# A change to a kernel

A Trainium2 kernel in raw Bass. Each change is traced through the code before it is run; then its result is given, and at the end why.

## The kernel

This version passes the check below. Parts that the changes do not touch are left out, as marked.

~~~python
from contextlib import ExitStack
import concourse.bass as bass
from concourse import mybir
F32 = mybir.dt.float32
F16 = mybir.dt.float16
ALU = mybir.AluOpType
ACT = mybir.ActivationFunctionType
AX = mybir.AxisListType
P = 128
B, S, E = 16, 128, 256
T = B * S
EC = E // P
HEADS = 16
KV, GRP = 8, 4
SUB, SD = 32, 8
# ... lines 16 to 20 left out
WSCALE = 256.0
INIT_LAMBDA = 0.8
LN_EPS = 1e-5
NE, NSH, TOPK, I = 8, 2, 2, 640
NX = NE + NSH
IC = I // P
PW = EC * I
HALVES = ((0, 3), (3, 5))
G = 4
NG, GT = B // G, G * P
STEPS = NSH * IC
# ... lines 32 to 36 left out
RINGS = (
# ... lines 38 to 45 left out
    (1, (("apv0", 2, 0), ("abk0", 2, 0), ("cpv0", 4, 0), ("cbk0", 4, 0))),
# ... lines 47 to 52 stand in the diff
    def __init__(self, sem, n, b, k=0):
        self.sem, self.n, self.b, self.k = sem, n, b, k
# ... lines 55 to 60 left out
class Turns:
    def __init__(self, rings, readers):
        self.readers, self.at, self.last = readers, {}, {}
# ... lines 64 to 70 left out
    def wait(self, pe, name, b, f=0):
        key = self.last[name, b, f]
        if key:
            sem, per = self.readers[key[0]]
            pe.wait_ge(sem, per * key[1] + (key[2] + 1 if per == FILLS else per))
class Attention:
    pass
def build(nc, a, out):
    ctx = ExitStack()
    sems = ExitStack()
    with sems, ctx:
        def sb(name, shape, dt=F32):
            return ctx.enter_context(nc.sbuf_tensor(name, shape, dt))
        def sem(name):
            return sems.enter_context(nc.semaphore(name))
        x_row = sb("x_row", [P, B, RW])
        x_all = x_row[:, :, 0:E]
        wst = sb("wst", [P, 2, PW])
        wsh = sb("wsh", [P, NSH, 3, 2, PW], F16)
        xin = sb("xin", [P, XR, RW])
        lg = sb("lg", [P, B, NE])
        id16, id32 = sb("id16", [P, P], F16), sb("id32", [P, P])
# ... lines 93 to 98 stand in the diff
        wq_hi, wq_lo = sb("wq_hi", [P, EC, 3 * E], F16), sb("wq_lo", [P, EC, 3 * E], F16)
        wo_hi, wo_lo = sb("wo_hi", [P, EC, E], F16), sb("wo_lo", [P, EC, E], F16)
        wr_hi, wr_lo = sb("wr_hi", [P, EC, NE], F16), sb("wr_lo", [P, EC, NE], F16)
        wr_st = sb("wr_st", [P, EC, NE])
# ... lines 103 to 108 left out
        def attention_tiles(p, vheads):
# ... lines 110 to 118 left out
            t.ve, t.rstd, t.pad = sb(p + "ve", [P, 1]), sb(p + "rstd", [P, 1]), sb(p + "pad", [P, 1])
# ... lines 120 to 127 left out
            t.s_bn, t.s_mv = sem(p + "bn"), sem(p + "mv")
            t.s_var, t.s_rstd_ok = sem(p + "var"), sem(p + "rstd_ok")
            return t
        x1_ready, x2_ready = sem("x1_ready"), sem("x2_ready")
        A = attention_tiles("a_", HEADS)
        C = attention_tiles("c_", KV)
        a_one, c_one, a_out = ps[:, 4, :], ps[:, 5, :], ps[:, 7, :]
# ... lines 135 to 141 left out
        A.x2t_hi, A.x2t_lo = sb("a_x2t_hi", [P, EC, P], F16), sb("a_x2t_lo", [P, EC, P], F16)
        A.s_xT, A.s_xhi, A.s_xlo, A.s_qk, A.s_vp = (sem("a_" + n) for n in ("xT", "xhi", "xlo", "qk", "vp"))
        A.s_rdve, A.s_rope = sem("a_rdve"), sem("a_rope")
        A.s_ge, A.s_gavg, A.s_g2, A.s_gp, A.s_gs = (sem("a_" + n) for n in ("ge", "gavg", "g2", "gp", "gs"))
# ... lines 146 to 151 stand in the diff
        s_set, s_pset = sem("s_set"), sem("s_pset")
        s_lam, s_lam_exp = sem("s_lam"), sem("s_lam_exp")
        s_x, s_ctx = [sem(f"s_x{k}") for k in range(3)], sem("s_ctx")
        N_CONST = 9
        flat = wst[:].rearrange("p k n -> p (k n)")
# ... lines 157 to 160 left out
        s_xwhi, s_xwlo = sem("s_xwhi"), sem("s_xwlo")
        xs = nc.dram_tensor("xs", (ROWS, RW), F32, kind="Internal").ap()
        acc = nc.dram_tensor("acc", (P + T, E), F32, kind="Internal").ap()
        def load_piece(sp, row, k):
            sp.dma_start(wst[:, k % 2, :], a["wx"][bass.ds(row, 1)].rearrange("o p n -> (o p) n")
                         ).then_inc(s_wst[k % 2], 16)
        def split_high(act, m, k, dst, half=None):
            if half != 1:
                act.wait_ge(s_wst[k % 2], 16 * (m + k // 2) + 16)
            c = slice(0, PW) if half is None else slice(half * PW // 2, (half + 1) * PW // 2)
            ins = act.activation(dst[:, c], wst[:, k % 2, c], ACT.Copy, scale=WSCALE)
            if half != 0:
                ins.then_inc(s_xwhi, 1)
        def split_low(dve, m, k, dst, hi, half=None):
            if half != 1:
                dve.wait_ge(s_xwhi, m + 1)
            c = slice(0, PW) if half is None else slice(half * PW // 2, (half + 1) * PW // 2)
            ins = dve.scalar_tensor_tensor(out=dst[:, c], in0=wst[:, k % 2, c], scalar=WSCALE, in1=hi[:, c],
                                           op0=ALU.mult, op1=ALU.subtract)
            if half != 0:
# ... lines 181 to 186 stand in the diff
            "aqT": (A.s_qm_in, 1), "akT": (A.s_kt_in, 1), "are": (A.s_reqt, 1),
# ... lines 188 to 197 left out
        def _(sp):
            xv = a["x"].rearrange("(b p) c -> p b c", p=P)
            sp.dma_start(x_all[:, 0:1, :], xv[:, 0:1, :]).then_inc(s_x[0], 16)
            sp.dma_start(id32[:], a["id32"]).then_inc(s_id, 16)
            sp.dma_start(wq_st, a["wqkvT"].rearrange("(c p) n -> p c n", p=P)).then_inc(s_wq, 16)
            for dst, src in ((id16, "id16"), (cos, "cos"), (sin, "sin"), (mask4, "mask4"),
                             (grp8, "grp8"), (gam, "gamma"), (bet, "beta")):
                sp.dma_start(dst[:], a[src]).then_inc(s_const, 16)
            sp.dma_start(lam_in[:], a["lams"].rearrange("p (k n) -> p k n", k=4)).then_inc(s_const, 16)
            sp.dma_start(mhalf[:], a["mhalf"]).then_inc(s_const, 16)
            sp.dma_start(x_all[:, 1:4, :], xv[:, 1:4, :]).then_inc(s_x[1], 16)
            sp.dma_start(wo_st, a["woT"].rearrange("(c p) n -> p c n", p=P)).then_inc(s_w, 16)
# ... lines 210 to 342 left out
        def _(act):
# ... lines 344 to 402 left out
            def exp(t, b, f):
                act.wait_ge(t.s_expfill, FILLS * b + f + 1)
                act.activation(t.pt[:, f, :, :].rearrange("p j n -> p (j n)"), score_bank(t, "e", b, f), ACT.Exp,
                               scale=(E // HEADS if t is A else SD) ** -0.5).then_inc(t.s_exped, 1)
            def ot_in(t, b, k):
                act.wait_ge(t.s_pv, 2 * b + k + 1)
                act.activation(t.ot[:, k, :], t.m[:, k, :], ACT.Copy).then_inc(t.s_ot[k], 1)
            def y_high(b):
                act.wait_ge(A.s_ynT, b + 1)
                act.activation(A.yt_hi[:], a_out[:, 0:E].rearrange("p (c n) -> p c n", c=EC),
                               ACT.Copy).then_inc(A.s_yhi, 1)
            def x2_high(b):
# ... lines 415 to 421 stand in the diff
                    exp(A, n - 2, 0)
# ... lines 423 to 435 left out
                if live(n - 1):
                    kt_in(A, a_one, n - 1)
                if live(n - 2):
# ... lines 439 to 444 stand in the diff
                if live(n - 4):
                    exp(C, n - 4, 0)
# ... lines 447 to 457 stand in the diff
                    exp(C, n - 4, 4)
                    exp(C, n - 4, 5)
# ... lines 460 to 465 stand in the diff
                if live(n - 3):
# ... lines 467 to 469 left out
                k, half = divmod(n - SHARED_HIGH, 2)
                if 0 <= k < NSH * 3:
# ... lines 472 to 477 stand in the diff
                body(n)
        @block.vector
        def _(dve):
            def weights_low(n, lo, hi, st):
                dve.wait_ge(s_whi, n)
                dve.scalar_tensor_tensor(out=lo[:], in0=st, scalar=WSCALE, in1=hi[:],
                                         op0=ALU.mult, op1=ALU.subtract).then_inc(s_set, 1)
            def setup():
                lq = lam_in[:].rearrange("p (q two) n -> p q two n", two=2)
                dve.tensor_tensor(lam_pr[:], lq[:, :, 0, :], lq[:, :, 1, :], ALU.mult).then_inc(s_set, 1)
                dve.wait_ge(s_set, 2)
                dve.tensor_reduce(lam_s[:], lam_pr[:], AX.X, ALU.add).then_inc(s_lam, 1)
# ... lines 490 to 492 left out
                dve.tensor_tensor(lam[:], lam_s[:, 0:1], lam_s[:, 1:2], ALU.subtract).then_inc(s_set, 1)
                dve.wait_ge(s_set, 5)
                dve.tensor_scalar(lam[:], lam[:], INIT_LAMBDA, None, ALU.add).then_inc(s_set, 1)
# ... lines 496 to 572 left out
            def add_self(b):
# ... lines 574 to 576 left out
                dve.scalar_tensor_tensor(out=A.y2[:], in0=a_out[:, 0:E], scalar=(1.0 - INIT_LAMBDA) / WSCALE,
                                         in1=x_all[:, b, :], op0=ALU.mult, op1=ALU.add).then_inc(A.s_add, 1)
# ... lines 579 to 581 left out
            def cross_mix(b):
                dve.wait_ge(C.s_rd, b + 1)
                for k in range(2):
                    o = C.m[:, k, :].rearrange("p (i g d) -> p i g d", i=4, g=4)[:, :, :, 0:SD]
                    dve.tensor_tensor(C.t1[:, k * P:(k + 1) * P].rearrange("p (g i d) -> p i g d", g=4, i=4), o,
                                      C.rd[:, 16 * k:16 * k + 16].rearrange("p (i g) -> p i g", i=4).unsqueeze(3)
                                      .to_broadcast([P, 4, 4, SD]), ALU.mult).then_inc(C.s_mix, 1)
            def cross_moments(b):
                dve.wait_ge(C.s_bn, b + 1)
                if b:
                    dve.wait_ge(x2_ready, b)
                dve.memset(C.pad[:], 0.0)
                dve.bn_aggr(C.mv[:], C.bn[:]).then_inc(C.s_mv, 1)
            def x2_low(b):
                dve.wait_ge(A.s_x2hi, b + 1)
                dve.tensor_tensor(A.x2t_lo[:], c_one[:, 0:E].rearrange("p (c n) -> p c n", c=EC), A.x2t_hi[:],
                                  ALU.subtract).then_inc(A.s_x2lo, 1)
# ... lines 599 to 604 stand in the diff
                    largest(C, n - 4, 1)
# ... lines 606 to 611 stand in the diff
                if live(n - 3):
# ... lines 613 to 617 left out
                    logits(n - 7)
# ... lines 619 to 626 stand in the diff
                    largest(A, n - 1, 0)
# ... lines 628 to 630 left out
                    moments(A, A.bn2, A.mv2, n - 3, A.s_bn2, A.s_mv2)
# ... lines 632 to 637 stand in the diff
                if live(n - 1):
                    largest(A, n - 1, 4)
                if live(n - 2):
                    mix_half(n - 2, 1)
# ... lines 642 to 647 stand in the diff
                    x_low(n)
# ... lines 649 to 662 left out
                if live(n - 5):
# ... lines 664 to 675 stand in the diff
                body(n)
                k, half = divmod(n - SHARED_HIGH - 2, 2)
                if 0 <= k < NSH * 3:
                    split_low(dve, k, k, wsh[:, k // 3, k % 3, 1, :], wsh[:, k // 3, k % 3, 0, :], half)
        @block.tensor
        def _(pe):
# ... lines 682 to 802 left out
            def x2_T(b):
                pe.wait_ge(x2_ready, b + 1)
# ... lines 805 to 808 left out
            def route(b):
                if b == 0:
                    pe.wait_ge(s_set, 4)
                pe.wait_ge(A.s_x2lo, b + 1)
# ... lines 813 to 818 stand in the diff
                    pe.matmul(ps[:, 5, 512 - WARM:], warm_in[:, 0:P], warm_in[:, 0:WARM], start=True, stop=True)
            def body(n):
# ... lines 821 to 826 left out
                if live(n - 2):
# ... lines 828 to 833 stand in the diff
                    route(n - 7)
# ... lines 835 to 859 left out
                if live(n - 1):
# ... lines 861 to 866 stand in the diff
                    exp_scores(A, n - 2, 6)
                    exp_scores(A, n - 2, 7)
                if live(n - 4):
# ... lines 870 to 875 stand in the diff
                    max_scores(A, n - 1, 0)
# ... lines 877 to 881 left out
                    values_self(n - 2, 1)
# ... lines 883 to 888 stand in the diff
                    if n == 1:
# ... lines 890 to 900 left out
                if live(n - 1):
# ... lines 902 to 907 stand in the diff
                    keep_warm(26)
                if live(n - 1):
                    max_scores(A, n - 1, 6)
                if live(n - 4):
                    exp_scores(C, n - 4, 4)
                    exp_scores(C, n - 4, 5)
# ... lines 914 to 919 stand in the diff
                if live(n - 1):
# ... lines 921 to 937 left out
                if live(n - 3):
                    max_scores(C, n - 3, 0)
# ... lines 940 to 954 stand in the diff
        return sems.enter_context(nc.semaphore(name))
    U32, I32 = mybir.dt.uint32, mybir.dt.int32
    BE = B * NE
    wr = sb("wr", [P, NE * 3, 2, PW], F16)
# ... lines 959 to 961 left out
    ht_hi, ht_lo = sb("ht_hi", [P, 2, GT], F16), sb("ht_lo", [P, 2, GT], F16)
# ... lines 963 to 966 left out
    before, tile_no = sb("before", [P, NE, NE]), sb("tile_no", [P, TILES])
    nought = sb("nought", [P, P], F16)
    above, ones = sb("above", [P, P], F16), sb("ones", [P, P], F16)
    early = [y_sb[:].rearrange("p k c -> p (k c)"), hs[:].bitcast(F32).rearrange("p k c -> p (k c)")]
    sg, key = sb("sg", [P, B, NE]), early[1][:, 0:BE].rearrange("p (b e) -> p b e", e=NE)
# ... lines 972 to 974 left out
    hits = sb("hits", [P, NE, B], F16)
    incl, slot = (early[1][:, k * BE:(k + 1) * BE].rearrange("p (e b) -> p e b", b=B) for k in (1, 2))
# ... lines 977 to 983 left out
    bn, mv = sb("e_bn", [P, B, 6]), sb("e_mv", [P, B, 2])
    BL = B // LOADS
    ve, rs, mr, mh = sb("e_ve", [P, BL]), sb("e_rs", [P, B]), sb("e_mr", [P, B]), sb("e_mh", [P, BL])
# ... lines 987 to 989 left out
    def sums(g):
        return ps[:, pair(g):pair(g) + 2, :].rearrange("p k (t c) -> p (k t) c", c=E)
    def turned_x(g):
        return ps[:, pair(g):pair(g) + 2, :]
# ... lines 994 to 1003 stand in the diff
# ... lines 1004 to 1007 left out
    f_hhi, f_hlo = sem("f_hhi"), sem("f_hlo")
    f_hT, f_hTin = sem("f_hT"), [sem("f_hTin0"), sem("f_hTin1")]
# ... lines 1010 to 1026 stand in the diff
    with nc.Block() as block:
        @block.sync
        def _(sp):
            for dst, src in ((rev, "rev"), (reset, "reset"), (tile_rows, "tile_rows"), (before, "before"),
                             (tile_no, "tile_no"), (above, "above"), (ones, "ones")):
# ... lines 1032 to 1049 stand in the diff
                        for g in range(NG):
                            sp.wait_ge(f_scat[g], 16 * TOPK * G)
                else:
                    sp.wait_ge(f_acc, 16 * (n - XR + 1))
                sp.dma_start(xin[:, n % XR, :], xsv[n]).then_inc(f_xin[n % XR], 16)
# ... lines 1055 to 1059 left out
            sp.wait_ge(f_acc, 16 * TILES)
            for k in range(LOADS):
                sp.dma_start(x_all[:, BL * k:BL * k + BL, :], rows[:, BL * k:BL * k + BL, :]).then_inc(c_ld[k], 16)
            for k in range(LOADS):
                sp.wait_ge(c_n, BL * (k + 1))
                sp.dma_start(out[k * BL * P:(k + 1) * BL * P, :].rearrange("(b p) c -> p b c", p=P),
                             x_all[:, BL * k:BL * k + BL, :]).then_inc(c_out, 16)
            sp.wait_ge(c_out, 16 * LOADS)
# ... lines 1068 to 1074 stand in the diff
                bs = slice(G * g, G * g + G)
                if k:
                    pool.wait_ge(f_scat[g], 16 * G)
# ... lines 1078 to 1084 left out
            def add_tile(n):
# ... lines 1086 to 1088 left out
                else:
                    pool.wait_ge(f_init, 16 * NG)
                row = xin[:, n % XR, E:E + 1].bitcast(U32)
                pool.indirect_dma_start(acc, bass.IndirectOffsetOnAxis(ap=row, axis=0), y_sb[:, n % 2, :], None,
                                        compute_op=ALU.add).then_inc(f_acc, 16)
            for n in range(TILES):
                add_tile(n)
# ... lines 1096 to 1110 stand in the diff
        def _(act):
# ... lines 1112 to 1118 stand in the diff
                act.wait_ge(f_up, h + 1)
                if not isinstance(h, int) or h >= 2:
                    act.wait_ge(f_hlo, h - 1)
                act.activation(th[:, k % 2, 0:n], gate[:, k % 2, 0:n], ACT.Silu, scale=1.0 / WSCALE
                               ).then_inc(f_th, 1)
# ... lines 1124 to 1141 stand in the diff
            def y_out(n):
# ... lines 1143 to 1145 left out
                act.activation(y_sb[:, n % 2, :], yr, ACT.Copy, scale=xin[:, n % XR, E + 1:E + 2]).then_inc(f_y, 1)
            def x_high(n, k):
# ... lines 1148 to 1155 stand in the diff
                    silu(HL + s, s, GT)
                    hidden_high(HL + s, s, ht_hi[:, s % 2, 0:GT])
# ... lines 1158 to 1162 left out
            def unit(n, i, m, k):
# ... lines 1164 to 1172 left out
                act.activation(ht[:, 0:HALVES[0][1], :, :].rearrange("p j r n -> p (j r n)"), htp[0],
                               ACT.Copy).then_inc(f_hTin[0], 1)
# ... lines 1175 to 1180 left out
        def _(dve):
            steps = Steps(f_dve, 200, 0)
            st = lambda ins: (steps.mark(ins), steps.wait(dve))
# ... lines 1184 to 1187 left out
            def scores():
                dve.wait_ge(f_exp, 1)
                dve.wait_ge(f_const, 16 * N_CONST)
                st(dve.tensor_scalar(sg[:], sg[:], 1.0, None, ALU.add))
                st(dve.reciprocal(sg[:], sg[:]))
            def choose(k):
                st(dve.tensor_reduce(top[k][:], sg[:], AX.X, ALU.max))
                st(dve.tensor_tensor(key[:], sg[:], over_b(top[k][:], NE), ALU.is_ge))
                st(dve.tensor_tensor(key[:], key[:], over_e(rev[:], B), ALU.mult))
                st(dve.tensor_reduce(kmax[:], key[:], AX.X, ALU.max))
                st(dve.tensor_tensor(oh[k][:], key[:], over_b(kmax[:], NE), ALU.is_equal))
                if k == 0:
                    st(dve.scalar_tensor_tensor(out=sg[:], in0=oh[k][:], scalar=-2.0, in1=sg[:],
                                                op0=ALU.mult, op1=ALU.add))
                else:
                    dve.tensor_tensor(hits[:].rearrange("p e b -> p b e"), oh[0][:], oh[1][:],
                                      ALU.add).then_inc(f_hits, 1)
            def weights_of_choices():
                st(dve.tensor_tensor(den[:], top[0][:], top[1][:], ALU.add))
                st(dve.reciprocal(den[:], den[:]))
                for k in range(TOPK):
                    dve.scalar_tensor_tensor(out=wgt[k][:], in0=top[k][:], scalar=1.0 / WSCALE, in1=den[:],
                                             op0=ALU.mult, op1=ALU.mult).then_inc(f_wgt, 1)
            def ranks():
                dve.wait_ge(f_rank, 1)
# ... lines 1213 to 1219 stand in the diff
                st(dve.tensor_reduce(te[:], cmp1[:], AX.X, ALU.add))
                st(dve.tensor_tensor(cmp2[:], over_e(te[:], NE), before[:], ALU.mult))
                st(dve.tensor_reduce(off[:], cmp2[:], AX.X, ALU.add))
                st(dve.tensor_tensor(end[:], off[:], te[:], ALU.add))
                st(dve.tensor_scalar(off[:], off[:], float(P), None, ALU.mult))
            def slots():
                st(dve.tensor_tensor(slot[:], slot[:], off[:].unsqueeze(2).to_broadcast([P, NE, B]), ALU.add))
                for k in range(TOPK):
                    st(dve.tensor_tensor(key[:], slot[:].rearrange("p e b -> p b e"), oh[k][:], ALU.mult))
                    st(dve.tensor_reduce(slf[:], key[:], AX.X, ALU.add))
                    dve.tensor_copy(sl[k][:], slf[:]).then_inc(f_slots, 1)
                    dve.wait_ge(f_slots, k + 1)
            def tile_experts():
                st(dve.tensor_tensor(cmp3[:], tile_no[:].unsqueeze(2).to_broadcast([P, TILES, NE]),
                                     over_e(end[:], TILES), ALU.is_ge))
                st(dve.tensor_reduce(tef[:], cmp3[:], AX.X, ALU.add))
                st(dve.tensor_scalar(tef[:], tef[:], float(NE - 1), None, ALU.min))
# ... lines 1237 to 1243 stand in the diff
                t = th[:, k % 2, 0:n]
                dve.wait_ge(f_th, h + 1)
                dve.scalar_tensor_tensor(out=t, in0=t, scalar=1.0 / WSCALE, in1=up[:, k % 2, 0:n],
                                         op0=ALU.mult, op1=ALU.mult).then_inc(f_hid, 1)
            def hidden_low(h, k, dst, hi):
                dve.wait_ge(f_hhi, h + 1)
                dve.tensor_tensor(dst, th[:, k % 2, 0:dst.shape[-1]], hi, ALU.subtract).then_inc(f_hlo, 1)
            def spread(b):
                dve.wait_ge(c_ld[b // BL], 16)
                st(dve.bn_stats(bn[:, b, :], x_all[:, b, :]))
                dve.bn_aggr(mv[:, b, :], bn[:, b, :]).then_inc(c_var, 1)
            def add_group(g):
                dve.wait_ge(f_gdown, g + 1)
                dve.wait_ge(f_scat[g], 16 * TOPK * G)
                for t in range(2):
                    xa = x_all[:, G * g + 2 * t:G * g + 2 * t + 2, :]
# ... lines 1260 to 1302 stand in the diff
                for s in range(STEPS):
                    swiglu(HL + s, s, GT)
                    hidden_low(HL + s, s, ht_lo[:, s % 2, 0:GT], ht_hi[:, s % 2, 0:GT])
# ... lines 1306 to 1337 left out
            for b in range(G * EG, B):
                dve.wait_ge(f_gy, 2 * EG + (b - G * EG) // 2 + 1)
                spread(b)
        @block.tensor
        def _(pe):
            def group_T(g):
                for t in range(G):
                    for c in range(EC):
                        ins = pe.transpose(turned_x(g)[:, c, t * P:(t + 1) * P], x_all[:, G * g + t, c * P:(c + 1) * P],
                                           id32[:])
                ins.then_inc(f_gT, 1)
            def split_products(o, ls, rs_, first=True, last=True):
                n, m = 0, 3 * len(ls)
                for l, r in zip(ls, rs_):
                    for x, y in ((0, 0), (0, 1), (1, 0)):
                        ins = pe.matmul(o, l[x], r[y], start=(first and n == 0), stop=(last and n == m - 1),
                                        skip_group_check=not (first and last))
                        n += 1
                return ins
            def group_up(g, h, s):
                e, j = s // IC, s % IC
                if not isinstance(h, int) or h >= 2:
                    pe.wait_ge(f_hid, h - 1)
# ... lines 1361 to 1367 stand in the diff
                ins.then_inc(f_up, 1)
            def group_down(g, h, s):
                e, j, p = s // IC, s % IC, s % 2
                if s == 0:
                    for k in range(G // 2):
# ... lines 1373 to 1403 stand in the diff
                for c in range(EC):
                    ins = pe.transpose(xrp[:, c * P:(c + 1) * P], xin[:, n % XR, c * P:(c + 1) * P], id32[:])
                ins.then_inc(f_xT, 1)
            def tile_up(n, k, half, w):
                pe.wait_ge(f_hid, HR + 2 * n + half - 1)
# ... lines 1409 to 1416 left out
            def h_T(n, half):
                pe.wait_ge(f_hlo, HR + 2 * n + half + 1)
# ... lines 1419 to 1424 left out
            def down(n, w):
                for half in range(2):
                    pe.wait_ge(f_hTin[half], n + 1)
                if not isinstance(n, int) or n:
                    pe.wait_ge(f_y, n)
                split_products(yr, [(ht[:, j, 0, :], ht[:, j, 1, :]) for j in range(IC)],
                               [(w(2, 0, j * E, E), w(2, 1, j * E, E)) for j in range(IC)]).then_inc(f_down, 1)
# ... lines 1432 to 1444 stand in the diff
                if n == 0:
                    group_down(EG - 1, HR - 1, STEPS - 1)
# ... lines 1447 to 1456 left out
                else:
                    pe.wait_ge(f_gy, 2 * EG)
# ... lines 1459 to 1524 left out
~~~

## The check

Each version is built for the chip and then run in the instruction-level simulator with its race detector on. The run must end, and the outputs must be finite and agree with the reference within bounds. A version can fail by a data race, a semaphore race, a deadlock, NaN or inf, wrong values, a read of memory that it has not written, or a refusal by the build. The simulator fills memory that was never written with NaN and refuses most reads of bytes that still belong to an earlier tile. The race detector takes semaphore waits and drains, with what follows from them, as order. Queue order serves between TensorE's matmuls and transposes, except in the row-tile case below; on another engine it does not order a compute instruction's write after an earlier compute instruction's read, whatever the distance. It also counts as data races, when nothing orders them, two engines on one PSUM bank and 32-partition quadrant, reads included; two matmuls from different row tiles of one tiling mode into one bank and quadrant; and two Pool instructions in which different Q7 cores both read or both write the same 16 partitions, the cores being counted from each operand's start partition. A wait on an engine's compute instruction covers its earlier compute instructions. Most reads of SBUF or PSUM bytes last written under another tensor's name are refused, padding included.

## Change 1, to the kernel above

~~~diff
--- before.py
+++ after.py
@@ -47,6 +47,12 @@
     (1, (("yT", 3, 0), ("cbk1", 5, 0), ("out", 3, 0), ("apv1", 2, 0), ("abk1", 2, 0), ("gm", 2, 0), ("cpv1", 4, 0))),
 )
 ITERATIONS = B + 7
+HOLD = 20
+UNITS = 2 * STEPS
+SPARE = {key: k for k, key in enumerate(
+    [(17, p) for p in (3, 4, 5, 6, 7)] + [(n, p) for n in (18, 19) for p in (1, 2, 3, 4, 5, 6, 7)]
+    + [(20, p) for p in (3, 5, 7)] + [(21, 5)])}
+assert len(SPARE) == UNITS + 3
 WARM = 240
 SHARED_HIGH = 3
 class Steps:
@@ -93,6 +99,7 @@
         mhalf, eps = sb("mhalf", [P, 1]), sb("eps", [P, 1])
         ps = ctx.enter_context(nc.psum_tensor("ps", [P, 8, 512], F32))
         top = ctx
+        wr_at = nc.sbuf_base
         ctx = ExitStack()
         ctx_all = sb("ctx_all", [P, B, CTX])
         zero = sb("zero", [P, RW])
@@ -146,6 +153,11 @@
         A.s_yn, A.s_ynT, A.s_yhi, A.s_ylo, A.s_wo = (sem("a_" + n) for n in ("yn", "ynT", "yhi", "ylo", "wo"))
         A.s_add, A.s_bn2, A.s_mv2 = sem("a_add"), sem("a_bn2"), sem("a_mv2")
         A.s_x2T, A.s_x2hi, A.s_x2lo, A.s_lgm, A.s_lgc = (sem("a_" + n) for n in ("x2T", "x2hi", "x2lo", "lgm", "lgc"))
+        pre_hi, pre_lo = sb("pre_hi", [P, EC, GT], F16), sb("pre_lo", [P, EC, GT], F16)
+        pre_h = sb("pre_h", [P, 2, GT // 2])
+        sb("below_hold", [P, wr_at + HOLD * 4 * PW - nc.sbuf_base], mybir.dt.uint8)
+        hold = sb("hold", [P, 2, STEPS, GT], F16)
+        p_pe, p_act, p_dve, p_hhi, p_hlo = sem("p_pe"), sem("p_act"), sem("p_dve"), sem("p_hhi"), sem("p_hlo")
         s_const, s_id = sem("s_const"), sem("s_id")
         s_wq, s_w = sem("s_wq"), sem("s_w")
         s_whi = sem("s_whi")
@@ -181,6 +193,9 @@
                 ins.then_inc(s_xwlo, 1)
         def live(b):
             return 0 <= b < B
+        def unit_rows(u):
+            p = u // STEPS
+            return slice(p * GT // 2, (p + 1) * GT // 2)
         turns = Turns(RINGS, {
             "am": (A.s_maxed, FILLS), "cm": (C.s_maxed, FILLS), "ae": (A.s_exped, FILLS), "ce": (C.s_exped, FILLS),
             "xT": (A.s_xlo, 1), "qk": (A.s_rdve, 3), "v": (A.s_vin, 1),
@@ -415,7 +430,31 @@
                 act.wait_ge(A.s_x2T, b + 1)
                 act.activation(A.x2t_hi[:], c_one[:, 0:E].rearrange("p (c n) -> p c n", c=EC),
                                ACT.Copy).then_inc(A.s_x2hi, 1)
+            def pre_high(p):
+                c = slice(p * GT // 2, (p + 1) * GT // 2)
+                act.wait_ge(p_pe, p + 1)
+                act.activation(pre_hi[:, :, c], a_one.rearrange("p (c n) -> p c n", c=EC), ACT.Copy
+                               ).then_inc(p_act, 1)
+            def pre_silu(u):
+                act.wait_ge(p_pe, u + 3)
+                if u >= 2:
+                    act.wait_ge(p_hlo, u - 1)
+                act.activation(pre_h[:, u % 2, :], a_one[:, 0:GT // 2], ACT.Silu, scale=1.0 / WSCALE
+                               ).then_inc(p_act, 1)
+            def pre_hidden_high(u):
+                act.wait_ge(p_dve, u + 3)
+                act.activation(hold[:, 0, u % STEPS, unit_rows(u)], pre_h[:, u % 2, :], ACT.Copy).then_inc(p_hhi, 1)
+            def spare(n, at):
+                if (n, at) in SPARE:
+                    u = SPARE[n, at] - 2
+                    if u < 0:
+                        pre_high(u + 2)
+                    if u >= 1:
+                        pre_hidden_high(u - 1)
+                    if 0 <= u < UNITS:
+                        pre_silu(u)
             def body(n):
+                spare(n, 1)
                 if live(n - 5):
                     ot_in(C, n - 5, 1)
                 if live(n - 2):
@@ -439,6 +478,8 @@
                     exp(A, n - 2, 7)
                 if live(n - 3):
                     cross_k_high(n - 3)
+                spare(n, 2)
+                spare(n, 3)
                 if live(n - 2):
                     ot_in(A, n - 2, 0)
                     ot_in(A, n - 2, 1)
@@ -447,11 +488,13 @@
                     exp(C, n - 4, 1)
                 if live(n - 1):
                     v_in(n - 1)
+                spare(n, 4)
                 if live(n - 4):
                     exp(C, n - 4, 2)
                     exp(C, n - 4, 3)
                 if live(n - 6):
                     x2_high(n - 6)
+                spare(n, 5)
                 if live(n):
                     x_high(n)
                 if live(n - 4):
@@ -460,6 +503,7 @@
                 if live(n - 3):
                     cross_q_high(n - 3)
                     kt_in(C, c_one, n - 3)
+                spare(n, 6)
                 if live(n - 4):
                     exp(C, n - 4, 6)
                     exp(C, n - 4, 7)
@@ -472,6 +516,7 @@
                     split_high(act, 0, k, wsh[:, k // 3, k % 3, 0, :], half)
                 if live(n - 1):
                     reqt_in(A, a_one, n - 1)
+                spare(n, 7)
             body(0)
             setup()
             for n in range(1, ITERATIONS):
@@ -599,6 +644,28 @@
             def logits(b):
                 dve.wait_ge(A.s_lgm, b + 1)
                 dve.tensor_scalar(lg[:, b, :], c_one[:, E:E + NE], 1.0 / WSCALE, None, ALU.mult).then_inc(A.s_lgc, 1)
+            def pre_low(p):
+                c = slice(p * GT // 2, (p + 1) * GT // 2)
+                dve.wait_ge(p_act, p + 1)
+                dve.tensor_tensor(pre_lo[:, :, c], a_one.rearrange("p (c n) -> p c n", c=EC), pre_hi[:, :, c],
+                                  ALU.subtract).then_inc(p_dve, 1)
+            def pre_gated(u):
+                dve.wait_ge(p_act, u + 3)
+                dve.scalar_tensor_tensor(out=pre_h[:, u % 2, :], in0=pre_h[:, u % 2, :], scalar=1.0 / WSCALE,
+                                         in1=a_one[:, GT // 2:], op0=ALU.mult, op1=ALU.mult).then_inc(p_dve, 1)
+            def pre_hidden_low(u):
+                dve.wait_ge(p_hhi, u + 1)
+                dve.tensor_tensor(hold[:, 1, u % STEPS, unit_rows(u)], pre_h[:, u % 2, :],
+                                  hold[:, 0, u % STEPS, unit_rows(u)], ALU.subtract).then_inc(p_hlo, 1)
+            def spare(n, at):
+                if (n, at) in SPARE:
+                    u = SPARE[n, at] - 2
+                    if u < 0:
+                        pre_low(u + 2)
+                    if u >= 1:
+                        pre_hidden_low(u - 1)
+                    if 0 <= u < UNITS:
+                        pre_gated(u)
             def body(n):
                 if live(n - 4):
                     largest(C, n - 4, 0)
@@ -606,6 +673,7 @@
                     largest(C, n - 4, 2)
                     largest(C, n - 4, 3)
                     largest(C, n - 4, 4)
+                    spare(n, 1)
                     largest(C, n - 4, 5)
                 if live(n - 1):
                     qm_in(A, a_one, n - 1)
@@ -619,8 +687,10 @@
                 if live(n - 5):
                     cross_divide(n - 5)
                     cross_mix(n - 5)
+                spare(n, 2)
                 if live(n - 4):
                     reqt_in(C, c_one, n - 4)
+                spare(n, 3)
                 if live(n - 3):
                     add_self(n - 3)
                 if live(n - 1):
@@ -632,6 +702,7 @@
                 if live(n - 1):
                     largest(A, n - 1, 2)
                     largest(A, n - 1, 3)
+                spare(n, 4)
                 if live(n - 2):
                     mix_divide(n - 2)
                     mix_lambda(n - 2)
@@ -642,6 +713,7 @@
                     mix_half(n - 2, 0)
                 if live(n - 6):
                     x2_low(n - 6)
+                spare(n, 5)
                 if live(n - 1):
                     largest(A, n - 1, 5)
                 if live(n):
@@ -664,12 +736,14 @@
                     spread(C, C.y, C.bn, n - 5, C.s_y, C.s_bn)
                 if live(n - 2):
                     group_out(n - 2)
+                spare(n, 6)
                 if live(n):
                     rope_first(n)
                 if live(n - 5):
                     cross_moments(n - 5)
                 if live(n):
                     rope_straight(n)
+                spare(n, 7)
             body(0)
             setup()
             for n in range(1, ITERATIONS):
@@ -813,6 +887,37 @@
                 turns.wait(pe, "rt", b)
                 split_matmul(c_one[:, E:E + NE], lambda c: A.x2t_hi[:, c, :], lambda c: A.x2t_lo[:, c, :],
                              lambda c: wr_hi[:, c, :], lambda c: wr_lo[:, c, :], EC).then_inc(A.s_lgm, 1)
+            def pre_T(p):
+                if p == 0:
+                    pe.wait_ge(x2_ready, G)
+                else:
+                    pe.wait_ge(p_dve, p)
+                for t in range(G // 2):
+                    for c in range(EC):
+                        ins = pe.transpose(a_one[:, c * GT // 2 + t * P:c * GT // 2 + (t + 1) * P],
+                                           x_all[:, p * G // 2 + t, c * P:(c + 1) * P], id32[:])
+                ins.then_inc(p_pe, 1)
+            def pre_up(u):
+                if u == 0:
+                    pe.wait_ge(s_xwlo, 3 * NSH)
+                pe.wait_ge(p_dve, u + 2)
+                e, j = u % STEPS // IC, u % IC
+                for m in range(2):
+                    n = 0
+                    for c in range(EC):
+                        at = slice(c * I + j * P, c * I + (j + 1) * P)
+                        for l, x in ((0, pre_hi), (0, pre_lo), (1, pre_hi)):
+                            ins = pe.matmul(a_one[:, m * GT // 2:(m + 1) * GT // 2], wsh[:, e, m, l, at],
+                                            x[:, c, unit_rows(u)], start=(n == 0), stop=(n == 3 * EC - 1))
+                            n += 1
+                ins.then_inc(p_pe, 1)
+            def spare(n, at):
+                if (n, at) in SPARE:
+                    u = SPARE[n, at] - 2
+                    if u < 0:
+                        pre_T(u + 2)
+                    elif u < UNITS:
+                        pre_up(u)
             warm_in = id32[:].bitcast(F16)
             def keep_warm(k):
                 for _ in range(k):
@@ -828,6 +933,7 @@
                     exp_scores(A, n - 2, 1)
                 if live(n - 4):
                     max_scores(C, n - 4, 3)
+                spare(n, 1)
                 if n in (2, 3):
                     keep_warm(2)
                 if live(n - 7):
@@ -861,6 +967,7 @@
                     stack_k(A, a_one, n - 1)
                 if live(n - 5):
                     back_T(C, n - 5, 1)
+                spare(n, 2)
                 if n in (2, 3):
                     keep_warm(2)
                 if live(n - 2):
@@ -870,6 +977,7 @@
                     restack(C, c_one, n - 4)
                 if live(n - 3):
                     out_project(n - 3)
+                spare(n, 3)
                 if n == 1:
                     keep_warm(8)
                 if live(n - 1):
@@ -883,6 +991,7 @@
                 if live(n - 4):
                     exp_scores(C, n - 4, 0)
                     exp_scores(C, n - 4, 1)
+                spare(n, 4)
                 if live(n - 1):
                     max_scores(A, n - 1, 2)
                     max_scores(A, n - 1, 3)
@@ -902,6 +1011,7 @@
                     max_scores(A, n - 1, 5)
                 if live(n - 6):
                     x2_T(n - 6)
+                spare(n, 5)
                 if live(n):
                     x_T(n)
                 if n == 0:
@@ -914,6 +1024,7 @@
                     values_cross(n - 4, 0)
                 if live(n - 3):
                     stack_k(C, c_one, n - 3)
+                spare(n, 6)
                 if live(n - 4):
                     exp_scores(C, n - 4, 6)
                     exp_scores(C, n - 4, 7)
@@ -940,15 +1051,16 @@
                     max_scores(C, n - 3, 1)
                 if live(n - 4):
                     back_T(C, n - 4, 0)
+                spare(n, 7)
             for n in range(ITERATIONS):
                 body(n)
         attention.close()
         ctx.close()
         ctx = top
         experts(nc, a, out, ctx, sems, ps, x_all, x_row, wst, wsh, lg, id16, id32, xin, xs, acc,
-                s_xwlo, load_piece, split_high, split_low)
+                s_xwlo, load_piece, split_high, split_low, hold)
 def experts(nc, a, out, ctx, sems, ps, x_all, x_row, wst, wsh, lg, id16, id32, xin, xs, acc,
-            s_xwlo, load_piece, split_high, split_low):
+            s_xwlo, load_piece, split_high, split_low, hold):
     def sb(name, shape, dt=F32):
         return ctx.enter_context(nc.sbuf_tensor(name, shape, dt))
     def sem(name):
@@ -994,10 +1106,11 @@
     yr = ps[:, 4, 0:E]
     htp = [ps[:, 5 + 2 * k, :].bitcast(F16)[:, 0:(c1 - c0) * 2 * P] for k, (c0, c1) in enumerate(HALVES)]
     xrp = ps[:, 6, 0:E]
-    rank, total = ps[:, 7, 0:BE], ps[:, 7, 256:256 + BE]
+    rank, total = ps[:, 3, 0:BE], ps[:, 3, 256:256 + BE]
     f_const, f_dve, f_nought = sem("f_const"), sem("f_dve"), sem("f_nought")
     f_neg, f_exp, f_hits, f_rank, f_slots, f_tiles = (
         sem("f_neg"), sem("f_exp"), sem("f_hits"), sem("f_rank"), sem("f_slots"), sem("f_tiles"))
+    f_ranked = sem("f_ranked")
     f_scat = [sem(f"f_scat{g}") for g in range(NG)]
     f_wcol, f_wgt, f_init = sem("f_wcol"), sem("f_wgt"), sem("f_init")
     f_gT, f_ghi, f_glo = sem("f_gT"), sem("f_ghi"), sem("f_glo")
@@ -1010,17 +1123,20 @@
     f_gdown, f_gy = sem("f_gdown"), sem("f_gy")
     f_down, f_y = sem("f_down"), sem("f_y")
     f_acc = sem("f_acc")
-    c_mh, c_var, c_ve, c_rs, c_mr, c_nmr, c_n, c_out = (sem("w_" + n_) for n_ in (
-        "mh", "var", "ve", "rs", "mr", "nmr", "n", "out"))
+    c_var, c_pow, c_n, c_out = (sem("w_" + n_) for n_ in ("var", "pow", "n", "out"))
+    POWERS = 4
     c_ld = [sem(f"w_ld{k}") for k in range(LOADS)]
     N_CONST = 7
     EG = NG - 1
-    HR = STEPS * EG
+    HR = STEPS * (EG - 1)
     HL = HR + 2 * TILES
-    PPG = NE * 3 // EG
+    NP = NE * 3
+    FIRST = NP - STEPS * (EG - 1)
+    def pieces_of(g, s):
+        return range(FIRST) if g == 0 else (FIRST + STEPS * (g - 1) + s,)
     SPREAD_FROM, NORM_FROM = 3, 4
     ADD_AT, TURN_AT = STEPS - 4, STEPS - 3
-    first_piece = lambda g: STEPS - PPG if g == 0 else 0
+    RANK_AT = STEPS - 2
     def routed_tiles(eng, unit):
         for k in range(TILES):
             unit(k, 0, 0, k)
@@ -1032,18 +1148,18 @@
                 sp.dma_start(dst[:], a[src]).then_inc(f_const, 16)
             xsv = xs.rearrange("(n p) c -> n p c", p=P)
             rows = acc[P:P + T, :].rearrange("(b p) c -> p b c", p=P)
-            def piece(q, s):
+            def piece(q):
                 sp.wait_ge(s_xwlo, NSH * 3 + q - 1)
-                load_piece(sp, q, s)
+                load_piece(sp, q, q)
             def first_sum(g):
                 sp.wait_ge(f_gy, 2 * g + 2)
                 sp.dma_start(rows[:, G * g:G * g + G, :], x_all[:, G * g:G * g + G, :]).then_inc(f_init, 16)
             sp.dma_start(rows[:, G * EG:, :], x_all[:, G * EG:, :]).then_inc(f_init, 16)
-            for g in range(EG):
-                for s in range(PPG):
-                    piece(PPG * g + s, s)
-                if g:
-                    first_sum(g - 1)
+            for q in range(NP):
+                piece(q)
+                if q == FIRST + STEPS - 1:
+                    first_sum(0)
+            first_sum(1)
             def load_tile(n):
                 if n < XR:
                     if n == 0:
@@ -1068,7 +1184,7 @@
         @block.gpsimd
         def _(pool):
             pool.memset(nought[:], 0.0).then_inc(f_nought, 1)
-            pool.memset(mh[:], -0.5).then_inc(c_mh, 1)
+            pool.memset(mh[:], -0.5).then_inc(f_nought, 1)
             pool.wait_ge(f_wgt, TOPK)
             pool.wait_ge(f_slots, TOPK)
             def scatter(g, k, nth):
@@ -1096,15 +1212,15 @@
             def power(k):
                 pool.wait_ge(c_var, BL * (k + 1))
                 t = slice(k * BL, (k + 1) * BL)
-                pool.tensor_scalar(ve[:], mv[:, t, 1], LN_EPS, None, ALU.add).then_inc(c_ve, 1)
-                pool.wait_ge(c_ve, k + 1)
+                pool.tensor_scalar(ve[:], mv[:, t, 1], LN_EPS, None, ALU.add).then_inc(c_pow, 1)
+                pool.wait_ge(c_pow, POWERS * k + 1)
                 if k == 0:
-                    pool.wait_ge(c_mh, 1)
-                pool.tensor_tensor(rs[:, t], ve[:], mh[:], ALU.pow).then_inc(c_rs, 1)
-                pool.wait_ge(c_rs, k + 1)
-                pool.tensor_tensor(mr[:, t], mv[:, t, 0], rs[:, t], ALU.mult).then_inc(c_mr, 1)
-                pool.wait_ge(c_mr, k + 1)
-                pool.tensor_scalar(mr[:, t], mr[:, t], -1.0, None, ALU.mult).then_inc(c_nmr, 1)
+                    pool.wait_ge(f_nought, 2)
+                pool.tensor_tensor(rs[:, t], ve[:], mh[:], ALU.pow).then_inc(c_pow, 1)
+                pool.wait_ge(c_pow, POWERS * k + 2)
+                pool.tensor_tensor(mr[:, t], mv[:, t, 0], rs[:, t], ALU.mult).then_inc(c_pow, 1)
+                pool.wait_ge(c_pow, POWERS * k + 3)
+                pool.tensor_scalar(mr[:, t], mr[:, t], -1.0, None, ALU.mult).then_inc(c_pow, 1)
             for k in range(LOADS):
                 power(k)
         @block.scalar
@@ -1112,7 +1228,7 @@
             act.wait_ge(f_neg, 1)
             act.activation(sg[:], sg[:], ACT.Exp, scale=-1.0).then_inc(f_exp, 1)
             def group_high(g):
-                act.wait_ge(f_gT, g + 1)
+                act.wait_ge(f_gT, g)
                 for c in range(EC):
                     act.activation(xg_hi[:, c, :], turned_x(g)[:, c, :], ACT.Copy).then_inc(f_ghi, 1)
             def silu(h, k, n):
@@ -1124,18 +1240,21 @@
             def hidden_high(h, k, dst):
                 act.wait_ge(f_hid, h + 1)
                 act.activation(dst, th[:, k % 2, 0:dst.shape[-1]], ACT.Copy).then_inc(f_hhi, 1)
+            def piece_high(q):
+                if q == HOLD:
+                    act.wait_ge(f_gdown, 1)
+                split_high(act, 0, NSH * 3 + q, wr[:, q, 0, :])
             def group(g):
                 for s in range(STEPS):
-                    h = STEPS * g + s
+                    h = STEPS * (g - 1) + s
                     silu(h, s, GT)
-                    k = s - first_piece(g)
-                    if 0 <= k < PPG:
-                        split_high(act, NSH * 3 // 2 + PPG // 2 * g, k, wr[:, PPG * g + k, 0, :])
-                    if s == STEPS - 1 and g < NG - 1:
+                    for q in pieces_of(g, s):
+                        piece_high(q)
+                    if s == STEPS - 1:
                         group_high(g + 1)
                     hidden_high(h, s, ht_hi[:, s % 2, 0:GT])
             def norm(k):
-                act.wait_ge(c_nmr, k + 1)
+                act.wait_ge(c_pow, POWERS * (k + 1))
                 for b in range(k * BL, (k + 1) * BL):
                     act.activation(x_all[:, b, :], x_all[:, b, :], ACT.Identity, bias=mr[:, b:b + 1],
                                    scale=rs[:, b:b + 1]).then_inc(c_n, 1)
@@ -1148,8 +1267,10 @@
                 act.wait_ge(f_xT, n + 1)
                 act.activation(xr_hi[:, k % 2, :, :].rearrange("p c n -> p (c n)"), xrp,
                                ACT.Copy).then_inc(f_xhi, 1)
-            group_high(0)
-            for g in range(EG):
+            group_high(1)
+            for q in pieces_of(0, 0):
+                piece_high(q)
+            for g in range(1, EG):
                 group(g)
             def last_group():
                 for s in range(STEPS):
@@ -1213,7 +1334,8 @@
                 flat = lambda v: v.rearrange("p e b -> p (e b)")
                 st(dve.tensor_tensor_scan(flat(incl), reset[:], total, 0.0, ALU.mult, ALU.add))
                 st(dve.tensor_tensor(flat(slot), flat(incl), total, ALU.subtract))
-                st(dve.tensor_tensor(flat(slot), flat(slot), rank, ALU.add))
+                dve.tensor_tensor(flat(slot), flat(slot), rank, ALU.add).then_inc(f_ranked, 1)
+                dve.wait_ge(f_ranked, 1)
             def offsets():
                 st(dve.tensor_tensor(cmp1[:], incl[:, :, B - 1:B].to_broadcast([P, NE, T // P]),
                                      over_e(tile_rows[:], NE), ALU.is_gt))
@@ -1237,7 +1359,7 @@
                 dve.tensor_scalar(tei[:], tef[:], 3.0, None, ALU.mult).then_inc(f_tiles, 1)
             def group_low(g):
                 for c in range(EC):
-                    dve.wait_ge(f_ghi, EC * g + c + 1)
+                    dve.wait_ge(f_ghi, EC * (g - 1) + c + 1)
                     dve.tensor_tensor(xg_lo[:, c, :], turned_x(g)[:, c, :], xg_hi[:, c, :], ALU.subtract
                                       ).then_inc(f_glo, 1)
             def swiglu(h, k, n):
@@ -1260,43 +1382,40 @@
                     dve.scalar_tensor_tensor(out=xa, in0=ps[:, pair(g) + t, :].rearrange("p (b c) -> p b c", c=E),
                                              scalar=1.0 / WSCALE, in1=xa, op0=ALU.mult, op1=ALU.add
                                              ).then_inc(f_gy, 1)
-            def piece_low(g, s, half):
-                k = s - first_piece(g)
-                if 0 <= k < PPG:
-                    w = wr[:, PPG * g + k, :, :]
-                    split_low(dve, NSH * 3 + PPG * g + k, k, w[:, 1, :], w[:, 0, :], half)
-            def group(g, extra=None):
+            def piece_low(q, half=None):
+                w = wr[:, q, :, :]
+                split_low(dve, NSH * 3 + q, q, w[:, 1, :], w[:, 0, :], half)
+            def group(g):
                 for s in range(STEPS):
-                    h = STEPS * g + s
+                    h = STEPS * (g - 1) + s
                     swiglu(h, s, GT)
-                    if s == STEPS - 1 and g < NG - 1:
+                    if s == STEPS - 1:
                         group_low(g + 1)
-                    piece_low(g, s, 0)
+                    for q in pieces_of(g, s):
+                        piece_low(q, 0)
                     hidden_low(h, s, ht_lo[:, s % 2, 0:GT], ht_hi[:, s % 2, 0:GT])
-                    if s == ADD_AT and g:
+                    if s == ADD_AT:
                         add_group(g - 1)
-                    piece_low(g, s, 1)
-                    if extra:
-                        extra(s)
-            def routing(s):
-                if s == 0:
-                    scores()
-                    choose(0)
-                elif s == 1:
-                    choose(1)
-                elif s == 2:
-                    weights_of_choices()
-                elif s == 4:
-                    ranks()
-                elif s == 5:
-                    offsets()
-                elif s == 6:
-                    slots()
-                elif s == 7:
-                    tile_experts()
+                    for q in pieces_of(g, s):
+                        piece_low(q, 1)
+                    if g == 1 and s == 0:
+                        slots()
+                    elif g == 1 and s == 1:
+                        tile_experts()
+            def routing():
+                scores()
+                choose(0)
+                group_low(1)
+                choose(1)
+                piece_low(0)
+                weights_of_choices()
+                piece_low(1)
+                ranks()
+                piece_low(2)
+                offsets()
+                piece_low(3)
             dve.tensor_scalar(sg[:], lg[:], -87.0, None, ALU.max).then_inc(f_neg, 1)
-            group_low(0)
-            group(0, extra=routing)
+            routing()
             for g in range(1, EG):
                 group(g)
             def last_group():
@@ -1361,7 +1480,7 @@
                 for dst, m in ((gate, 0), (up, 1)):
                     for c in range(EC):
                         if s == 0 and m == 0:
-                            pe.wait_ge(f_glo, EC * g + c + 1)
+                            pe.wait_ge(f_glo, EC * (g - 1) + c + 1)
                         at = slice(c * I + j * P, c * I + (j + 1) * P)
                         ins = split_products(dst[:, s % 2, :], [(wsh[:, e, m, 0, at], wsh[:, e, m, 1, at])],
                                              [(xg_hi[:, c, :], xg_lo[:, c, :])], c == 0, c == EC - 1)
@@ -1373,31 +1492,35 @@
                         pe.matmul(ps[:, pair(g) + k, :].rearrange("p (j n) -> p j n", n=P), nought[:],
                                   nought[:].unsqueeze(1).to_broadcast([P, 512 // P, P]),
                                   start=True, stop=False, skip_group_check=True)
-                pe.wait_ge(f_hlo, h + 1)
+                if g:
+                    pe.wait_ge(f_hlo, h + 1)
                 for t in range(G):
                     r = slice(t * P, (t + 1) * P)
-                    ins = split_products(sums(g)[:, t, :], [(ht_hi[:, p, r], ht_lo[:, p, r])],
+                    ins = split_products(sums(g)[:, t, :],
+                                         [(ht_hi[:, p, r], ht_lo[:, p, r]) if g else
+                                          (hold[:, 0, s, r], hold[:, 1, s, r])],
                                          [(wsh[:, e, 2, 0, j * E:(j + 1) * E], wsh[:, e, 2, 1, j * E:(j + 1) * E])],
                                          first=False, last=(s == STEPS - 1))
                 if s == STEPS - 1:
                     ins.then_inc(f_gdown, 1)
-            def group(g, rank_at=None):
+            def rank_products():
+                pe.wait_ge(f_const, 16 * N_CONST)
+                pe.wait_ge(f_hits, 1)
+                hf = hits[:].rearrange("p e b -> p (e b)")
+                pe.matmul(rank, above[:], hf, start=True, stop=True)
+                pe.matmul(total, ones[:], hf, start=True, stop=True).then_inc(f_rank, 1)
+            def group(g):
                 for s in range(STEPS):
-                    h = STEPS * g + s
+                    h = STEPS * (g - 1) + s
+                    if h == 1:
+                        pe.wait_ge(f_ranked, 1)
                     group_up(g, h, s)
-                    if s == rank_at:
-                        pe.wait_ge(f_const, 16 * N_CONST)
-                        pe.wait_ge(f_hits, 1)
-                        hf = hits[:].rearrange("p e b -> p (e b)")
-                        pe.matmul(rank, above[:], hf, start=True, stop=True)
-                        pe.matmul(total, ones[:], hf, start=True, stop=True).then_inc(f_rank, 1)
                     if s:
                         group_down(g, h - 1, s - 1)
-                    elif g:
+                    elif g > 1:
                         group_down(g - 1, h - 1, STEPS - 1)
                     if s == TURN_AT:
-                        if g:
-                            pe.wait_ge(f_gy, 2 * g)
+                        pe.wait_ge(f_gy, 2 * g)
                         group_T(g + 1)
             def x_T(n):
                 pe.wait_ge(f_xin[n % XR], 16 * (n // XR + 1))
@@ -1432,13 +1555,17 @@
             def weights_of(n):
                 e = pe.value_load(tei[0:1, bass.ds(n, 1)], min_val=0, max_val=3 * (NE - 1))
                 return lambda m, r, lo, w_: wr[:, bass.ds(e + m, 1), r, lo:lo + w_].rearrange("p o n -> p (o n)")
-            group_T(0)
-            pe.wait_ge(f_nought, 1)
-            for g in range(EG):
-                group(g, rank_at=None if g else 3)
+            group_T(1)
+            pe.wait_ge(f_nought, 2)
+            for s in range(STEPS):
+                group_down(0, None, s)
+                if s == RANK_AT:
+                    rank_products()
+            for g in range(1, EG):
+                group(g)
             pe.wait_ge(s_xwlo, 3 * NX)
             pe.wait_ge(f_tiles, 1)
-            pe.wait_ge(f_glo, EC * NG)
+            pe.wait_ge(f_glo, EC * EG)
             x_T(0)
             w = weights_of(0)
             for n in range(TILES):
~~~

### Trace

1. Hunks in order.
- Constants: `HOLD`, `UNITS`, `SPARE`.
- `wr_at` and the new tiles `pre_hi/lo`, `pre_h`, `below_hold`, `hold`, with five `p_*` semaphores.
- `unit_rows`.
- ACT, DVE and PE `pre_*` functions and seven `spare` points each, in bank 4 (`a_one`).
- `hold` is passed to `experts`.
- `rank/total` move from bank 7 to bank 3, and `f_ranked` is added.
- Five power semaphores become `c_pow` and `f_nought`.
- `HR` drops to `STEPS*(EG-1)`, and weight pieces are respread by `pieces_of`.
- SP piece order, Pool `power`, ACT/DVE/PE group loops for g = 1, 2, group 0's down product from `hold`, and `routing` before the groups.

2. Counts. STEPS = 2·5 = 10 and UNITS = 20. SPARE has 5+14+3+1 = 23 = UNITS+3. ITERATIONS = 23, so n = 21 exists. Keys 0 and 1 are the two transposes, keys 2 to 21 are u = 0..19, and key 22 only drains u = 19.

3. Memory of `hold`. PW = 1280, and one `wr` piece is 2·1280·2 = 5120 = 4·PW bytes. `hold` is 2·10·512·2 = 20480 bytes, four pieces. With the pad it starts at `wr_at + 20*5120`, so it covers pieces 20 to 23, and ends where `wr` (24 pieces) ends. `wr` is the first tile printed in `experts`, after `ctx = top`. Whether attention fits below 102400 bytes needs left-out shapes, so that sum cannot be formed.
Is `hold` read after another name wrote it? Piece 20 = FIRST+10+6 falls at g = 2, s = 6, and `if q == HOLD: act.wait_ge(f_gdown, 1)` precedes it. `f_gdown` reaches 1 on the last group-0 matmul, which covers the earlier ones. DVE follows through `s_xwhi`. Closed.

4. Handshake in bank 4. `p_pe` is 1, 2 for the transposes, then u+3. `p_act` and `p_dve` count alike.
- u = 0: PE waits `p_dve` 2 (both `pre_low`), ACT waits `p_pe` 3, DVE waits `p_act` 3.
- u = 9: PE waits 11, which is `pre_gated(8)`; ACT waits 12, DVE 12.
- u = 19: PE waits 21, ACT 22, DVE 22.
Each engine touches the bank only after the previous one, reads included.
`pre_h[u%2]` is rewritten after `p_hlo >= u-1`, which is `pre_hidden_low(u-2)`. `pre_hidden_high(u)` waits `p_dve` u+3, its own gating. Closed.

5. Does `pre_T(0)` at (17,3) meet an older reader of `a_one`? It waits only `x2_ready >= 4`. The printed `a_one` uses (`kt_in`, `qm_in`, `reqt_in`, `stack_k`) are for n-1, so the last is b = 15 in iteration 16, ending with ACT's `reqt_in`. PE in iteration 17 first issues `exp_scores(A, 15, ...)`, which consume that output. Their wait body is left out, as is the ring of bank 4, but that operand must be awaited. `x2_ready >= 4` covers x_all rows 0..3.

6. Indices. `pre_T` writes columns 256c+128t, t = 0,1. `pre_up` gives 256 columns for gate and 256 for up, both in one 2 KiB bank. The second `start=True` clears bits of a finished group and leaves its data, as the Trainium skill's PSUM page says. At u = 13: e = 3//5 = 0, j = 13%5 = 3, rows 256:512, hold step 3. At u = 19: e = 1, j = 4. These match `s // IC, s % IC` in `group_down`. The scaling matches `swiglu`. Each DVE instruction has at most one PSUM tensor. `s_xwlo` reaches 6 at the end of DVE iteration 16, since (16-5) = 11 gives k = 5, half 1, before (17,5).

7. Can the spare points deadlock? PE at point p+1 needs ACT and DVE through point p.
- DVE before point 2 needs `route(n-7)` and `back_T(C, n-5, 1)`, both before PE point 2. `back_T` needs ACT's `ot_in(C, n-5, 1)`, just after ACT point 1.
- DVE before point 3 needs `restack(C)`, before PE point 3.
- ACT before point 4 needs `values_self(n-2,1)` and `exp_scores(C,·,1)`, before PE point 4.
- DVE before point 5 needs x2_T, before PE point 5.
- ACT before point 6 needs `stack_k(C)`, before PE point 6.
- At (17,3) ACT stands after `exp(A,15,7)`; PE issued those scores between points 2 and 3.
- ACT (18,3) waits DVE (18,2), whose needs are those above.
Places of `max_scores(C,·,4)`, `back_T(A)` and the group mean are left out. No cycle is seen in the printed lines.

8. Experts, PE start. `group_T(1)` uses pair(1), `group_down(0)` pair(0); the old code likewise filled the next pair while summing. Bank 7 for rank would now be shared with turned_x if pair(1) is 6,7; the change uses bank 3. Assuming gate on banks 0,1 and up on 2,3 (definition left out), h = 0 touches 0 and 2, and h = 1 waits `f_ranked`. That increment is on the DVE's last read of `rank`, covering the scan and subtract. `nought` and `mh` both count on `f_nought`; waiting for 2 is stricter than before and covers both.

9. Group counts. `f_gT` is 1 for g = 1, and ACT waits g. `f_ghi/f_glo` use EC*(g-1), and the final wait EC*EG = 6 equals three groups × 2. `f_hid` and `f_hlo` start from h = 0 at g = 1; HR = 20 stays even, so buffer parity holds. `f_gdown`: g = 0 gives 1, and `add_group(0)` at g = 1, s = 6 waits 1. `f_gy` becomes 2; PE at s = 7 waits 2·1, then `group_T(2)` reuses pair(0). For g = 2: `group_down(1, 9, 9)` at s = 0, gdown 2, `f_gy` 4, `group_T(3)`. Turned_x(1) is overwritten by the nought matmul at s = 1, after `f_glo` was awaited in `group_up(1)` at s = 0.

10. Pieces. FIRST = 24-20 = 4. ACT passes k = 6+q with m = 0: q = 0 waits 16·3+16 = 64, the fourth load of slot 0 after three shared ones; q = 23 waits 16·14+16 = 240, the fifteenth load of slot 1 (3+12). Right. SP q = 2 waits `s_xwlo` 7, given by `piece_low(0)` within routing, whose own wait is for ACT's `piece_high(0)`. `ranks` waits PE, which before that waits only `f_nought`, `f_hits` and constants. After q = 13 SP waits `f_gy` 2, at DVE s = 6; piece 14 is needed only in g = 2. `add_group(0)` needs scatters, which need `slots()` at g = 1, s = 0, six steps earlier. No cycle.

11. `c_pow`: all four increments per k are Pool's. Waits 4k+1, 4k+2 and 4k+3 precede each dependent instruction, and `norm` waits 4(k+1), the fourth. Every increment comes from one engine in queue order, and `ve` of k+1 is rewritten after 4k+2 was awaited. Semaphore count rises by 5+1-4 = 2; the total cannot be formed.

12. Weighing. No fault follows from the printed lines. The riskiest new access is the read of `hold` across the handover to `wr`, closed by `act.wait_ge(f_gdown, 1)` at q == HOLD. Next comes `pre_T(0)` in bank 4, closed by the iteration-17 scores depending on `reqt_in`. What remains open is left-out layout and the order of a few PE calls. The forecast is a pass.

Verdict before the run: it passes the check (chance of passing: 80 in 100).

### Result

The version passed the check. It also gave the right result on a Trainium2 chip.

## Why change 1 passed

A near version read memory that it had not written, or went out of bounds:

~~~text
RuntimeError: Attempt to read data for sbuf tensor wr (id: 89) accessed memory that's potentially conflicting with
  - hold (line 89, 
~~~

From that version to this one:

~~~diff
--- before.py
+++ after.py
@@ -1059,7 +1059,7 @@
         ctx = top
         experts(nc, a, out, ctx, sems, ps, x_all, x_row, wst, wsh, lg, id16, id32, xin, xs, acc,
-                s_xwlo, load_piece, split_high, split_low)
+                s_xwlo, load_piece, split_high, split_low, hold)
 def experts(nc, a, out, ctx, sems, ps, x_all, x_row, wst, wsh, lg, id16, id32, xin, xs, acc,
-            s_xwlo, load_piece, split_high, split_low):
+            s_xwlo, load_piece, split_high, split_low, hold):
     def sb(name, shape, dt=F32):
         return ctx.enter_context(nc.sbuf_tensor(name, shape, dt))
@@ -1135,6 +1135,4 @@
     def pieces_of(g, s):
         return range(FIRST) if g == 0 else (FIRST + STEPS * (g - 1) + s,)
-    held = wr[:, HOLD:HOLD + 4, :, :].rearrange("p q r n -> p (q r n)").rearrange(
-        "p (r s n) -> p r s n", r=2, s=STEPS)
     SPREAD_FROM, NORM_FROM = 3, 4
     ADD_AT, TURN_AT = STEPS - 4, STEPS - 3
@@ -1501,5 +1499,5 @@
                     ins = split_products(sums(g)[:, t, :],
                                          [(ht_hi[:, p, r], ht_lo[:, p, r]) if g else
-                                          (held[:, 0, s, r], held[:, 1, s, r])],
+                                          (hold[:, 0, s, r], hold[:, 1, s, r])],
                                          [(wsh[:, e, 2, 0, j * E:(j + 1) * E], wsh[:, e, 2, 1, j * E:(j + 1) * E])],
                                          first=False, last=(s == STEPS - 1))
~~~

The riskiest place is the handover of the bytes of `hold` from attention to `experts`. ACT and DVE write them as `hold` through `pre_hidden_high` and `pre_hidden_low`. `below_hold` pads the address to `wr_at + HOLD * 4 * PW`, so the tile lies over the last four pieces of `wr`. The check's rule decides: most reads of bytes last written under another tensor's name are refused, the near version's read among them.

This version passes `hold` into `experts`, and group 0's down product reads `(hold[:, 0, s, r], hold[:, 1, s, r])`, the name that wrote the bytes. The near version read the same bytes through `held = wr[:, HOLD:HOLD + 4, :, :]...`. Its message names both sides: a read for `wr` that conflicts with `hold`. By the printed shapes that view has the same layout, so the fault is one of name; on the chip the same bytes would likely have been read (not run).

Reading under the old name is sound only until `wr` takes the bytes. `if q == HOLD: act.wait_ge(f_gdown, 1)` holds piece 20's first write until group 0's last matmul, and pieces 21 to 23 follow on ACT. DVE's low half waits for `s_xwhi`, which ACT raises after it. Those pieces are then written under `wr` before they are read.

The trace in hindsight. Step 3 decided it: it placed `hold` over pieces 20 to 23 and closed the overwrite with the `f_gdown` wait. It did not state that the reading name must match the writing name, though it asked about names; the near version shows that this mattered. Recounted: 23 keys, 20480 bytes, 102400 bytes, load waits 64 and 240, `s_xwlo` 6 after iteration 16. Steps 3, 5, 7, 8 and 11 rested partly on left-out lines: the attention tiles' sizes, the wait in `exp_scores`, the place of several PE calls, the banks of `gate` and `up`, and the semaphore total. The pass settles these for the build and the simulator; the right chip result agrees.

To carry over. When a change carries data in a tile across a reallocation of its bytes, check that the reader uses the tensor name that wrote them, and that the new owner's first write waits for the last such read.
